# A change to a kernel

A Trainium2 kernel in raw Bass. Each change is traced through the code before it is run; then its result is given, and at the end why.

## The inputs

From the reference program:

~~~python
kernel_name = 'mk_gps_d2_gnn_r16_e1eab3'
~~~

The reference program's inputs, by name, type and shape:

~~~text
x: float32 [3125, 256]
src: int32 [50000]
dst: int32 [50000]
edge_weight: float32 [50000]
L0_gnn_W1: float32 [256, 256]
L0_gnn_b1: float32 [256]
L0_gnn_W2: float32 [256, 256]
L0_gnn_b2: float32 [256]
L0_mix_w_qkv: float32 [768, 256, 5]
L0_mix_bn_gamma: float32 [768]
L0_mix_bn_beta: float32 [768]
L0_mix_w_dw: float32 [768, 1, 5]
L0_mix_w_pw: float32 [768, 32, 1]
L0_mix_w_res: float32 [256, 512, 1]
L0_mix_b_res: float32 [256]
L0_ffn_Wr: float32 [256, 8]
L0_ffn_br: float32 [8]
L0_ffn_W1: float32 [8, 256, 512]
L0_ffn_b1: float32 [8, 512]
L0_ffn_W2: float32 [8, 512, 256]
L0_ffn_b2: float32 [8, 256]
L0_ffn_gamma: float32 [256]
L0_ffn_beta: float32 [256]
L1_gnn_W1: float32 [256, 1024]
L1_gnn_b1: float32 [1024]
L1_gnn_W2: float32 [1024, 256]
L1_gnn_b2: float32 [256]
L1_mix_kln_weight: float32 [8, 1, 32]
L1_mix_kln_bias: float32 [8, 1, 32]
L1_mix_vln_weight: float32 [8, 1, 32]
L1_mix_vln_bias: float32 [8, 1, 32]
L1_ffn_gate_w: float32 [256, 16]
L1_ffn_gate_b: float32 [16]
L1_ffn_w1: float32 [16, 256, 512]
L1_ffn_b1: float32 [16, 512]
L1_ffn_w2: float32 [16, 512, 256]
L1_ffn_b2: float32 [16, 256]
L1_ffn_gamma: float32 [256]
L1_ffn_beta: float32 [256]
~~~

## The kernel

This version passes the check below. Parts that the changes do not touch are left out, as marked.

~~~python
import math
from contextlib import ExitStack
import numpy as np
import concourse.bass as bass
from concourse import mybir
F32 = mybir.dt.float32
I32 = mybir.dt.int32
U32 = mybir.dt.uint32
BF16 = mybir.dt.bfloat16
ALU = mybir.AluOpType
ACT = mybir.ActivationFunctionType
AX = mybir.AxisListType
ds = bass.ds
P = 128
N = 3125
D = 256
KD = D // P
E = 50000
U = 5
T = -(-N // P)
NP = T * P
NI = T // U
TAIL = N - (T - 1) * P
assert T % U == 0
C = 4
GE = C * P
B = 4
G = -(-E // (GE * B)) * B
GB = G // B
W = 96
MAXR = -(-N // W)
NA = NP + P
BIG = 16384.0
CH = U * P
HALF = CH // 2
NCH = NP // CH
TD = 3 * D
KQ = TD // P
HID1 = 1024
# ... lines 40 to 48 stand in the diff
class Asked:
# ... lines 50 to 60 left out
class Chain:
    def __init__(self, engine, semaphore):
        self.engine, self.semaphore = engine, semaphore
        self.before, self.n, self.base = 0, 0, None
    def __call__(self, instruction):
        instruction.then_inc(self.semaphore, 1)
        self.n += 1
        at = self.before + self.n
        self.engine.wait_ge(self.semaphore, at if self.base is None else self.base + at)
    def enter(self, i, per):
        self.before, self.n, self.per, self.base = self.before + self.n, 0, per, i * per
    def leave(self, times):
        assert self.n == self.per, (self.n, self.per)
        self.before, self.n, self.base = self.before + self.per * times, 0, None
def kernel_body(nc, A, out):
    with ExitStack() as ctx:
        def sb(name, shape, dt=F32):
            return ctx.enter_context(nc.sbuf_tensor(name, shape, dt))
        semaphores = {}
        def S(name):
            if name not in semaphores:
# ... lines 82 to 89 stand in the diff
        ones = sb("ones", [P, P])
# ... lines 91 to 108 stand in the diff
        nm = sb("nm", [P, T])
# ... lines 110 to 119 stand in the diff
            for n in sizes:
                found.append(work[:, at:at + n])
                at += n
            assert at <= NWORK, at
# ... lines 124 to 130 stand in the diff
        srow = mflat[0:G, 0:GE].bitcast(I32)
        drow = mflat[0:G, GE:2 * GE].bitcast(I32)
        wrow = mflat[0:G, 2 * GE:3 * GE]
# ... lines 134 to 156 stand in the diff
        gb0 = v3(gb0_, D)
        wr = v3(f0r_[:, 0:KD * E0], E0)
        r0 = v3(f0r_[:, KD * E0:KD * E0 + 10 * E0], E0)
# ... lines 160 to 166 stand in the diff
        kv = v3(kvp_[:, 0:D], P)
        kt1, kt2 = v3(kvp_[:, D:2 * D], P), v3(kvp_[:, 2 * D:3 * D], P)
# ... lines 169 to 180 stand in the diff
            eng.wait_ge(S("stages"), 5 * k)
        def col(ap, t):
            return ap[:, ds(t, 1)]
        def tile_of(ap, t):
            return ap[:, ds(t, 1), :].rearrange("p a b -> p (a b)")
# ... lines 186 to 202 left out
        def root_of(fn, ap, scale=1.0):
# ... lines 204 to 241 left out
                        after(i, u, i * U + u)
# ... lines 243 to 249 stand in the diff
                    a, b = (rs, nm) if table is None else table
                    nc.scalar.activation(tile_of(MB, t), tile_of(X, t), ACT.Identity, bias=col(b, t),
                                         scale=col(a, t)).then_inc(S(s + "_mb"), 1)
# ... lines 253 to 265 left out
        def gather_pool(pool, s, dram, n0, b):
            for q in range(B):
# ... lines 268 to 271 left out
                nc.gpsimd.sem_inc(S("idxs_seen"), 1)
                for j in range(C):
                    nc.gpsimd.indirect_dma_start(
                        out=gath[:, q, j, :], out_offset=None, in_=dram,
                        in_offset=bass.IndirectOffsetOnAxis(ap=idxs[:, q, j:j + 1], axis=0),
# ... lines 277 to 292 left out
        def windows(s, g, h, weighted):
            for j in range(C):
                at = rel[:, ds(g, 1), j:j + 1].rearrange("p a c -> p (a c)")
# ... lines 296 to 354 left out
        def slot(u):
            return PS[:, u % 4, 0:D]
        def slot_free(t, u):
            return t + 1 + {0: 4, 4: 1}.get(u, 0)
        def bank(u):
            return PS[:, u, 0:D]
        def up_pe(pe, s, c, weights, rhs, at0, units):
            for m, w in enumerate(weights):
                for h in range(2):
                    n = m * 2 + h
                    pe.wait_ge(S(s + "_upfree"), at0 + n + 1)
                    for k in range(KD):
                        ins = nc.tensor.matmul(PS[:, 4 + n % 4, 0:HALF], w[k], rhs(k, c * CH + h * HALF),
                                               start=k == 0, stop=k == KD - 1)
                    ins.then_inc(S(s + "_up"), 1)
        def up_act(act, s, c, units, at0, func, bias, into):
            for m in range(units // 2):
                for h in range(2):
                    n = m * 2 + h
                    act.wait_ge(S(s + "_up"), at0 + n + 1)
# ... lines 375 to 396 stand in the diff
            def load(dst, src, name):
                sp.dma_start(dst, src).then_inc(S(name), 16)
            sp.wait_ge(S("padded"), 4)
# ... lines 400 to 408 left out
            sp.wait_ge(S("bd_zero"), 1)
# ... lines 410 to 413 left out
            load(bres_, A["b_res"].partition_broadcast(P), "w_mix")
# ... lines 415 to 420 stand in the diff
            load(brow_[0:1, 0:D], row(A["g0_b1"]), "w_g0")
# ... lines 422 to 427 left out
            sp.wait_ge(S("routed"), 1)
# ... lines 429 to 448 left out
            stage_end(sp, 7)
# ... lines 450 to 472 stand in the diff
            sp.wait_ge(S("out"), 16 * (NI + 1))
        @block.gpsimd
        def _(pool):
# ... lines 476 to 478 left out
            nc.gpsimd.memset(X[:, T - 1, :], 0.0).then_inc(S("padded"), 1)
            nc.gpsimd.memset(bd_, 0.0).then_inc(S("bd_zero"), 1)
            nc.gpsimd.memset(ident[:, :], 0.0).then_inc(S("pool_set"), 1)
            nc.gpsimd.memset(valid[:, :], 1.0).then_inc(S("pool_set"), 1)
            nc.gpsimd.memset(blockones[:, :], 0.0).then_inc(S("pool_set"), 1)
            pool.wait_ge(S("pool_set"), 3)
            nc.gpsimd.affine_select(out=ident[:, :], in_=ident[:, :], compare_op=ALU.not_equal, fill=1.0,
                                    base=0, pattern=[[-1, P]], channel_multiplier=1).then_inc(S("consts"), 1)
            nc.gpsimd.affine_select(out=valid[:, :], in_=valid[:, :], compare_op=ALU.is_ge, fill=0.0,
                                    base=N - 1, pattern=[[-P, T]], channel_multiplier=-1).then_inc(S("consts"), 1)
            for q in range(4):
                pool.wait_ge(S("consts"), q + 2)
                nc.gpsimd.memset(blockones[32 * q:32 * q + 32, 32 * q:32 * q + 32], 1.0).then_inc(S("consts"), 1)
            pool.wait_ge(S("consts"), 6)
            nc.gpsimd.memset(ones[:, :], 1.0).then_inc(S("consts"), 1)
            nc.gpsimd.memset(zeros[:, :], 0.0).then_inc(S("consts"), 1)
# ... lines 495 to 500 stand in the diff
            stage_end(pool, 1)
# ... lines 502 to 507 left out
            stage_end(pool, 6)
# ... lines 509 to 514 stand in the diff
            root_of(fn, rs[:, :])
# ... lines 516 to 520 left out
            ln_tiles_act(act, "l0", scaled=True)
            act.wait_ge(S("gram"), 1)
            nc.scalar.activation(gram, PS[:, 5:7, 0:D], ACT.Copy).then_inc(S("gram_sb"), 1)
# ... lines 524 to 554 left out
            nc.scalar.activation(sc[:, 2, :], sc[:, 1, :], ACT.Sqrt).then_inc(S("m0_n4"), 1)
# ... lines 556 to 562 stand in the diff
                    act.wait_ge(S("n0_mm"), t + 1)
                    nc.scalar.activation(stg[:, u, :, :], XNT[:, :, ds(t * P, P)], ACT.Copy)\
                        .then_inc(S("n0_stg"), 1)
# ... lines 566 to 572 stand in the diff
            root_of(fn, rs[:, :])
            ln_tiles_act(act, "f0")
# ... lines 575 to 578 left out
            nc.scalar.sem_inc(S("f0_upfree"), 4)
# ... lines 580 to 586 left out
            epilogue_act(act, "f0z")
# ... lines 588 to 594 stand in the diff
                act.wait_ge(S("m1_c"), t + 1)
                nc.scalar.activation(csq, zb, ACT.Square).then_inc(S("m1_sq"), 1)
# ... lines 597 to 600 left out
            nc.scalar.sem_inc(S("g1_upfree"), 4)
# ... lines 602 to 606 left out
            root_of(fn, rs[:, :])
# ... lines 608 to 627 stand in the diff
                    ins = nc.tensor.transpose(PS[:, q, j * P:j * P + G], rows[:, j * P:(j + 1) * P], ident[0:G, 0:G])
# ... lines 629 to 631 left out
            nc.tensor.transpose(PS[0:1, 3, P:P + G], gb2[:, 1:2], ident[0:G, 0:G]).then_inc(S("tab_t"), 1)
# ... lines 633 to 637 left out
            ln_tiles_pe(pe, "l0", scaled=True)
# ... lines 639 to 701 left out
            nc.tensor.sem_inc(S("n0_mm"), U)
            pe.wait_ge(S("w_g0"), 16 * 4)
            pe.wait_ge(S("n0_brow"), 1)
            with pe.Fori(0, NI) as i:
                for u in range(U):
# ... lines 707 to 713 stand in the diff
                        nc.tensor.matmul(bank(u), stg[:, u, k, :], w1t[:, k, :], start=False, stop=False)
# ... lines 715 to 718 left out
            ln_tiles_pe(pe, "f0")
# ... lines 720 to 744 left out
            ln_tiles_pe(pe, "l1")
# ... lines 746 to 769 left out
            with pe.Fori(0, NCH) as c:
# ... lines 771 to 773 left out
                for u in range(U):
                    pe.wait_ge(S("g1_dfree"), slot_free(c * U + u, u))
# ... lines 776 to 781 left out
                                               start=False, stop=k == 7)
# ... lines 783 to 789 stand in the diff
                for k in range(KD):
                    ins = nc.tensor.matmul(PS[:, u, D:D + E1], stg2[:, u, k, :], gate[:, k, :],
# ... lines 792 to 826 stand in the diff
            fn = Asked(v, S("asked"), S("answered"))
# ... lines 828 to 833 left out
            v.sem_inc(S("tab_rows"), 2)
            ch(nc.vector.tensor_reduce(out=gb2[:, 1:2], in_=mf, axis=AX.X, op=ALU.max))
# ... lines 836 to 842 stand in the diff
            ch(nc.vector.tensor_copy(base0[:, :], PS[0:1, 3, 0:G]))
# ... lines 844 to 862 left out
            ch(nc.vector.tensor_tensor(lo, lo, n2, ALU.mult))
# ... lines 864 to 870 stand in the diff
            nc.vector.tensor_scalar(sc[:, 7, 0:KD], PS[:, 7, 0:KD], 1.0 / N, None, ALU.mult).then_inc(S("gram_sb"), 1)
# ... lines 872 to 877 left out
            v.sem_inc(S("bn_zz"), 1)
# ... lines 879 to 961 left out
            with v.Fori(0, NI) as i:
# ... lines 963 to 968 left out
                for u in range(U):
# ... lines 970 to 973 left out
                    nc.vector.scalar_tensor_tensor(out=tile_of(MB, t), in0=tile_of(MB, t), scalar=0.2,
                                                   in1=tile_of(MB, t), op0=ALU.mult, op1=ALU.max).then_inc(S("n0_y"), 1)
# ... lines 976 to 984 left out
                ch(ins)
# ... lines 986 to 992 stand in the diff
            nc.vector.tensor_scalar(ysum, ysum, 1.0 / N, None, ALU.mult).then_inc(S("f0_ysum"), 1)
# ... lines 994 to 1024 left out
            v.sem_inc(S("f0_w2s"), 1)
            nc.vector.sem_inc(S("f0_dfree"), U)
            with v.Fori(0, NCH) as c:
                for u in range(U):
                    t = c * U + u
                    v.wait_ge(S("f0_dn"), t + 1 + U)
                    nc.vector.tensor_tensor(tile_of(MB, t), tile_of(MB, t), slot(u), ALU.add)\
# ... lines 1032 to 1038 stand in the diff
            nc.vector.tensor_scalar(rel[:, 0:G, :], rel0[:, :, :], 0.0, None, ALU.add)
# ... lines 1040 to 1049 left out
            ch(nc.vector.tensor_reduce(out=dinvc[:, :], in_=diag, axis=AX.X, op=ALU.add))
# ... lines 1051 to 1057 stand in the diff
            def mixer1_dve(t, q):
                z8 = v3(zb, HC)
                if q == 0:
# ... lines 1061 to 1066 left out
                    nc.vector.tensor_tensor(z8, z8, mean, ALU.subtract).then_inc(S("m1_c"), 1)
# ... lines 1068 to 1103 left out
            nc.vector.sem_inc(S("g1_dfree"), U)
            with v.Fori(0, NCH) as c:
                for u in range(U):
                    t = c * U + u
                    v.wait_ge(S("g1_dn"), t + 1)
                    nc.vector.tensor_copy(stg1[:, u, :, :], XNT[:, :, ds(t * P, P)]).then_inc(S("g1_stg"), 1)
                for u in range(U):
                    t = c * U + u
                    v.wait_ge(S("g1_dn"), t + 1 + U)
                    nc.vector.tensor_tensor(tile_of(X, t), tile_of(X, t), slot(u), ALU.add)\
# ... lines 1114 to 1120 stand in the diff
                nc.vector.tensor_copy(stg2[:, u, :, :], XNT[:, :, ds(t * P, P)]).then_inc(S("f1_stg"), 1)
                v.wait_ge(S("f1_gate"), t + 1 + U)
                nc.vector.tensor_copy(tile_of(lg, t), PS[:, u, D:D + E1]).then_inc(S("f1_lg"), 1)
            ln_tiles_dve(v, "f1", extra=gate_dve)
# ... lines 1125 to 1131 left out
            p1, p2, i1, i2 = (sc[:, k, :] for k in (2, 3, 4, 5))
            fn.ask(nc.vector.tensor_tensor(sc[:, 0, :], top[:, :, 1], top[:, :, 0], ALU.subtract))
            ch(nc.vector.tensor_scalar(p1, sc[:, 1, :], 1.0, None, ALU.add))
            ch(nc.vector.reciprocal(p1, p1))
# ... lines 1136 to 1179 stand in the diff
    from concourse.bass_utils import run_bass_kernel_spmd
# ... lines 1181 to 1183 left out
    def by_partition(v):
        return np.swapaxes(v.reshape(*v.shape[:-1], -1, P), -1, -2)
    laid = {
# ... lines 1187 to 1193 left out
        "f0_w2": a["L0_ffn_W2"], "f0_b2": a["L0_ffn_b2"], "f0_gamma": a["L0_ffn_gamma"], "f0_beta": a["L0_ffn_beta"],
# ... lines 1195 to 1201 stand in the diff
    nc = bacc.Bacc("TRN2", target_bir_lowering=False, num_devices=1)
# ... lines 1203 to 1208 left out
~~~

## The check

Each version is built for the chip and then run in the instruction-level simulator with its race detector on. The run must end, and the outputs must be finite and agree with the reference within bounds. A version can fail by a data race, a semaphore race, a deadlock, NaN or inf, wrong values, a read of memory that it has not written, or a refusal by the build. The simulator fills memory that was never written with NaN and refuses most reads of bytes that still belong to an earlier tile. The race detector takes semaphore waits and drains, with what follows from them, as order. Queue order serves between TensorE's matmuls and transposes, except in the row-tile case below; on another engine it does not order a compute instruction's write after an earlier compute instruction's read, whatever the distance. It also counts as data races, when nothing orders them, two engines on one PSUM bank and 32-partition quadrant, reads included; two matmuls from different row tiles of one tiling mode into one bank and quadrant; and two Pool instructions in which different Q7 cores both read or both write the same 16 partitions, the cores being counted from each operand's start partition. A wait on an engine's compute instruction covers its earlier compute instructions. Most reads of SBUF or PSUM bytes last written under another tensor's name are refused, padding included.

## Change 1, to the kernel above

~~~diff
--- before.py
+++ after.py
@@ -40,9 +40,13 @@
 F0, E0 = 512, 8
 F1, E1 = 512, 16
 TOPK = 2
+TILES1 = (TOPK * N + E1 * (P - 1)) // P
+PAIRS = -(-TILES1 // 2)
+SLOTS = 2 * PAIRS * P
 HC = 32
 HEADS = D // HC
 CAPACITY = float(math.ceil(N * 1.25 / E0))
+NORMS = ("l0", "f0", "f0z", "l1", "f1", "f1z")
 MAXNORM = float(np.float32(1.0 - 1e-5))
 ATANH_MAX = math.atanh(MAXNORM)
 TINY = 1e-30
@@ -82,8 +86,9 @@
                 semaphores[name] = ctx.enter_context(nc.semaphore(name))
             return semaphores[name]
         X = sb("X", [P, T, D])
-        XNT = sb("XNT", [P, KD, NP])
-        ACC = sb("ACC", [P, KD + 1, NA])
+        big = sb("big", [P, KD * NP + (KD + 1) * NA])
+        XNT = big[:, 0:KD * NP].rearrange("p (k n) -> p k n", k=KD)
+        ACC = big[:, KD * NP:KD * NP + (KD + 1) * NA].rearrange("p (k n) -> p k n", k=KD + 1)
         MB = sb("MB", [P, T, D])
         ident = sb("ident", [P, P])
         iota = sb("iota", [P, W])
@@ -91,18 +96,20 @@
         zeros = sb("zeros", [P, P])
         ones16 = sb("ones16", [P, P], BF16)
         blockones = sb("blockones", [P, P])
-        idx = sb("idx", [P, G, C], I32)
-        rel0 = sb("rel0", [P, G, C])
-        rel = sb("rel", [P, G + 1, C])
-        ewt = sb("ewt", [P, G + 1, C])
+        before = sb("before", [P, P])
+        pcol = sb("pcol", [P, 2])
+        tables = sb("tables", [P, 4, (G + 1) * C])
+        def table(k):
+            return tables[:, k, :].rearrange("p (g c) -> p g c", c=C)
+        idx = table(0)[:, 0:G, :].bitcast(I32)
+        rel0 = table(1)[:, 0:G, :]
+        rel = table(2)
+        ewt = table(3)
         base0 = sb("base0", [1, G], I32)
         base = sb("base", [1, G], I32)
         rounds = sb("rounds", [1, 1], I32)
         farthest = sb("farthest", [1, 1])
-        idxs = sb("idxs", [P, B, C], I32)
-        gath = sb("gath", [P, B, C, D])
-        oh = sb("oh", [P, 2, C, W])
-        oh16 = sb("oh16", [P, 2, C, W], BF16)
+        idxs = sb("idxs", [P, U, C], I32)
         st = sb("st", [P, T, 6])
         mv = sb("mv", [P, T, 2])
         rs = sb("rs", [P, T])
@@ -110,10 +117,11 @@
         sc = sb("sc", [P, 8, T])
         valid = sb("valid", [P, T])
         dinvc = sb("dinvc", [P, T])
-        NWORK = 14720
+        NWORK = 20640
         work = sb("work", [P, NWORK])
         PS = ctx.enter_context(nc.psum_tensor("PS", [P, 8, 512], F32))
         xn_dram = nc.dram_tensor("xn_table", (NP, D), F32).ap()
+        xe_dram = nc.dram_tensor("expert_rows", (SLOTS + TOPK * P, D), F32).ap()
         xs_dram = nc.dram_tensor("xs_table", (NP, D), F32).ap()
         def areas(*sizes, start=0):
             at, found = start, []
@@ -124,7 +132,11 @@
             return found
         def v3(ap, b):
             return ap.rearrange("p (a b) -> p a b", b=b)
-        gflat = gath[:, :, :, :].rearrange("p s c d -> p (s c d)")
+        gflat, oh_, oh16_ = areas(B * C * D, 2 * C * W, C * W)
+        gath = gflat.rearrange("p (s c d) -> p s c d", s=B, c=C)
+        oh = oh_.rearrange("p (s c w) -> p s c w", s=2, c=C)
+        oh16 = oh16_.bitcast(BF16).rearrange("p (s c w) -> p s c w", s=2, c=C)
+        GATHER = B * C * D + 3 * C * W
         xb = v3(gflat[:, 0:U * D], D)
         hb = v3(gflat[:, U * D:2 * U * D], D)
         mflat = MB[:, :, :].rearrange("p t d -> p (t d)")
@@ -134,23 +146,23 @@
         sf, df, rf, mf = (mflat[0:G, k * GE:(k + 1) * GE] for k in range(3, 7))
         gb2 = mflat[0:G, 7 * GE:7 * GE + 4]
         H0T_, wc_, bd_, wres_, hh_, ks_, hsq_, ssq_, osq_, oo_, ff_, dw_, bn_, bres_ = areas(
-            KD * NP, KD * TD, KQ * P, 4 * D, 10 * P, 2 * P, KQ * P, KQ * P, 4 * P, 4 * P, 3 * P, KQ, 6 * KQ, D)
+            KD * NP, KD * TD, KQ * P, 4 * D, 10 * P, 2 * P, KQ * P, KQ * P, 4 * P, 4 * P, 3 * P, KQ, 6 * KQ, D, start=GATHER)
         H0T, wc, bd, wres = v3(H0T_, NP), v3(wc_, TD), v3(bd_, P), v3(wres_, D)
         hh = v3(hh_, P)
-        ks, hsq, ssq, osq, oo, ff, bn = (v3(a, P) for a in (ks_, hsq_, ssq_, osq_, oo_, ff_, bn_)) if False else (
+        ks, hsq, ssq, osq, oo, ff, bn = (
             v3(ks_, P), v3(hsq_, P), v3(ssq_, P), v3(osq_, P), v3(oo_, P), v3(ff_, P), v3(bn_, KQ))
         rr = v3(ssq_[:, 0:4 * P], P)
         bng, bnb, bns, bnt, bnu, bnm = (bn[:, i, :] for i in range(6))
         gram = v3(hh_[:, 0:KD * D], D)
-        zz, = areas(KD * TD, start=KD * NP + KD * TD + KQ * P + 4 * D + 10 * P)
+        zz, = areas(KD * TD, start=GATHER + KD * NP + KD * TD + KQ * P + 4 * D + 10 * P)
         zz = v3(zz, TD)
         msum = dw_[:, 0:0]
-        w1t_, w2t_, stg_, ust_, brow_ = areas(KD * D, KD * D, U * D, U * D, 3 * D)
+        w1t_, w2t_, stg_, ust_, brow_ = areas(KD * D, KD * D, U * D, U * D, 3 * D, start=GATHER)
         w1t, w2t = v3(w1t_, D), v3(w2t_, D)
         stg = stg_.rearrange("p (u k n) -> p u k n", u=U, k=KD)
         ust = ust_.rearrange("p (u k n) -> p u k n", u=U, k=KD)
         f0w1_, f0w2_, f0h_, f0b1_, f0row_, gb0_, f0r_ = areas(
-            TOPK * KD * F0, TOPK * 4 * D, TOPK * 4 * CH, TOPK * 4, 3 * D, 2 * D, 200)
+            TOPK * KD * F0, TOPK * 4 * D, TOPK * 4 * CH, TOPK * 4, 3 * D, 2 * D, 200, start=GATHER)
         f0w1 = f0w1_.rearrange("p (e k f) -> p e k f", e=TOPK, k=KD)
         f0w2 = f0w2_.rearrange("p (e k f) -> p e k f", e=TOPK, k=4)
         f0h = f0h_.rearrange("p (e k f) -> p e k f", e=TOPK, k=4)
@@ -160,7 +172,7 @@
         ysum = f0r_[:, 120:122]
         wexp = f0r_[:, 122:124]
         g1w1_, g1w2_, g1h_, g1b1_, g1row_, kvp_, vwb_, kwc_, z_, = areas(
-            KD * HID1, 8 * D, 8 * CH, 8, D, 4 * D, 2 * D, 8, 4 * D)
+            KD * HID1, 8 * D, 8 * CH, 8, D, 4 * D, 2 * D, 8, 4 * D, start=GATHER)
         g1w1, g1w2, g1h = v3(g1w1_, HID1), v3(g1w2_, D), v3(g1h_, CH)
         zb, csq = z_[:, 0:D], z_[:, D:2 * D]
         hst = v3(z_[:, 2 * D:2 * D + 4 * HEADS], HEADS)
@@ -169,12 +181,34 @@
         vwb, vbb = v3(vwb_[:, 0:D], P), v3(vwb_[:, D:2 * D], P)
         stg1 = gflat[:, 0:U * D].rearrange("p (u k n) -> p u k n", u=U, k=KD)
         stg2 = gflat[:, 2 * U * D:3 * U * D].rearrange("p (u k n) -> p u k n", u=U, k=KD)
-        e_w1_, e_w2_, e_h_, e_b1_, e_b2_, gb1_, gate_, grow_, lg_, wt_, top_, topi_ = areas(
-            2 * KD * F1, 2 * 4 * D, 4 * CH, 4 * E1, D, 2 * D, KD * E1, E1, T * E1, T * E1, T * 8, T * 8)
-        e_w1 = e_w1_.rearrange("p (s k f) -> p s k f", s=2, k=KD)
-        e_w2 = e_w2_.rearrange("p (s k f) -> p s k f", s=2, k=4)
-        e_h, gb1, gate = v3(e_h_, CH), v3(gb1_, D), v3(gate_, E1)
-        lg, wt, top, topi = v3(lg_, E1), v3(wt_, E1), v3(top_, 8), v3(topi_, 8).bitcast(U32)
+        e_w1 = big[:, 0:E1 * KD * F1].rearrange("p (e k f) -> p e k f", e=E1, k=KD)
+        e_w2_, = areas(E1 * 4 * D)
+        e_w2 = e_w2_.rearrange("p (e k f) -> p e k f", e=E1, k=4)
+        FREE1 = E1 * 4 * D
+        gate_, grow_ = areas(KD * E1, E1, start=GATHER)
+        gate = v3(gate_, E1)
+        lg_, o1_, o2_, cnt_, rk_, top_, topi_ = areas(*[T * E1] * 5, T * 8, T * 8, start=FREE1)
+        lg, o1, o2, cnt, rk = (v3(a, E1) for a in (lg_, o1_, o2_, cnt_, rk_))
+        top, topi = v3(top_, 8), v3(topi_, 8).bitcast(U32)
+        sct_, = areas(3 * D, start=FREE1 + 5 * T * E1 + 16 * T)
+        sct = v3(sct_, D)
+        NTILE = 2 * PAIRS
+        xs_, xt_, eh_, eht_, ys_, b3_, sel_, eji_, slots_ = areas(
+            2 * D, 2 * D, 2 * F1, 2 * F1, 2 * D, (F1 + D) // 2, P, NTILE, 2 * T, start=FREE1)
+        xs, xt, ys = v3(xs_, D), xt_.rearrange("p (s k n) -> p s k n", s=2, k=KD), v3(ys_, D)
+        eh, eht = v3(eh_, F1), eht_.rearrange("p (s k n) -> p s k n", s=2, k=4)
+        b3 = b3_.bitcast(BF16)
+        sel = v3(sel_.bitcast(BF16), P)
+        eji = eji_.bitcast(I32)
+        slots = v3(slots_.bitcast(I32), T)
+        wide = v3(eh_, E1)
+        nt_, ts_, te_ = (st[:, :, :].rearrange("p a b -> p (a b)")[:, k * E1:(k + 1) * E1] for k in range(3))
+        tflat = tables[:, :, :].rearrange("p a b -> p (a b)")
+        bf_, bg_ = (tflat[:, k * (F1 + D):(k + 1) * (F1 + D)] for k in range(2))
+        ej_ = tflat[:, 2 * (F1 + D):2 * (F1 + D) + NTILE]
+        cmb_, gb1_ = areas(U * TOPK * D, 2 * D)
+        cmb = cmb_.rearrange("p (u k d) -> p u k d", u=U, k=TOPK)
+        gb1 = v3(gb1_, D)
         block = ctx.enter_context(nc.Block())
         def stage_end(eng, k):
             eng.drain().then_inc(S("stages"), 1)
@@ -243,7 +277,7 @@
         def ln_tiles_act(act, s, table=None, scaled=False, free=None):
             nc.scalar.sem_inc(S(s + "_free"), U)
             if table is None:
-                act.wait_ge(S(s + "_nm"), 1)
+                act.wait_ge(S("norms"), NORMS.index(s) + 1)
             with act.Fori(0, NI) as i:
                 for u in range(U):
                     t = i * U + u
@@ -375,22 +409,23 @@
                     nc.scalar.activation(into(m)[:, h * HALF:(h + 1) * HALF], PS[:, 4 + n % 4, 0:HALF], func,
                                          bias=bias(m)).then_inc(S(s + "_upfree"), 1)
         def epilogue_act(act, s):
-            act.wait_ge(S(s + "_nm"), 1)
+            act.wait_ge(S("norms"), NORMS.index(s) + 1)
             with act.Fori(0, NI) as i:
                 for u in range(U):
                     t = i * U + u
                     nc.scalar.activation(tile_of(MB, t), tile_of(MB, t), ACT.Identity, bias=col(nm, t),
-                                         scale=col(rs, t)).then_inc(S(s + "_mbn"), 1)
+                                         scale=col(rs, t)).then_inc(S("mbn"), 1)
         def epilogue_dve(v, ch, s, gb):
             with v.Fori(0, NI) as i:
                 ch.enter(i, 3)
-                v.wait_ge(S(s + "_mbn"), i * U + U)
+                v.wait_ge(S("mbn"), i * U + U + (0 if s == "f0z" else T))
                 mb = MB[:, ds(i * U, U), :]
                 xx = X[:, ds(i * U, U), :]
                 ch(nc.vector.tensor_tensor(mb, mb, gb[:, 0:1, :].to_broadcast((P, U, D)), ALU.mult))
                 ch(nc.vector.tensor_tensor(mb, mb, gb[:, 1:2, :].to_broadcast((P, U, D)), ALU.add))
                 ch(nc.vector.tensor_tensor(xx, xx, mb, ALU.add))
-                v.sem_inc(S(s + "_x"), 1)
+                if s == "f1z":
+                    v.sem_inc(S("x_final"), 1)
             ch.leave(NI)
         @block.sync
         def _(sp):
@@ -415,6 +450,10 @@
             stage_end(sp, 1)
             table_store(sp, "l0", xn_dram)
             stage_end(sp, 2)
+            for h in range(KD):
+                sp.dma_start(xe_dram.rearrange("(t p) d -> p t d", p=P)[:, :, h * P:(h + 1) * P],
+                             zeros[:, :].rearrange("p (t d) -> p t d", t=1)
+                             .to_broadcast((P, SLOTS // P + TOPK, P))).then_inc(S("slots_zero"), 16)
             stage_end(sp, 3)
             load(w1t, A["g0_w1"].rearrange("(k p) o -> p k o", p=P), "w_g0")
             load(w2t, A["g0_w2"].rearrange("(k p) o -> p k o", p=P), "w_g0")
@@ -450,23 +489,24 @@
             stage_end(sp, 8)
             load(gate, A["f1_wg"].rearrange("(k p) e -> p k e", p=P), "w_gate")
             load(grow_[0:1, :], row(A["f1_bg"]), "w_gate")
-            load(e_b1_, A["f1_b1"], "w_f1")
-            load(e_b2_[0:E1, :], A["f1_b2"], "w_f1")
-            load(gb1[:, 0, :], A["f1_gamma"].partition_broadcast(P), "w_f1")
-            load(gb1[:, 1, :], A["f1_beta"].partition_broadcast(P), "w_f1")
-            with sp.Fori(0, E1 // 2) as i:
+            load(bf_[0:E1, 0:F1], A["f1_b1"], "w_gate")
+            load(bf_[0:E1, F1:F1 + D], A["f1_b2"], "w_gate")
+            stage_end(sp, 9)
+            load(e_w1, A["f1_w1"].rearrange("e (k p) f -> p e k f", p=P), "w_f1")
+            load(e_w2, A["f1_w2"].rearrange("e (k p) f -> p e k f", p=P), "w_f1")
+            sp.wait_ge(S("f1_scattered"), 1)
+            with sp.Fori(0, PAIRS + 1) as i:
                 for k in range(2):
-                    e = i * 2 + k
-                    sp.wait_ge(S("f1_wfree"), e + 1)
-                    load(e_w1[:, k, :, :], A["f1_w1"].rearrange("e (k p) f -> e p k f", p=P)[ds(e, 1), :, :, :]
-                         .rearrange("a p k f -> (a p) k f"), f"f1_w{k}")
-                    load(e_w2[:, k, :, :], A["f1_w2"].rearrange("e (k p) f -> e p k f", p=P)[ds(e, 1), :, :, :]
-                         .rearrange("a p k f -> (a p) k f"), f"f1_w{k}")
+                    sp.wait_ge(S("f1_tx"), i * 2 + k + 1)
+                    sp.dma_start(xs[:, k, :], xe_dram[ds((i * 2 + k) * P, P), :]).then_inc(S(f"f1_xs{k}"), 16)
+            stage_end(sp, 10)
+            load(gb1[:, 0, :], A["f1_gamma"].partition_broadcast(P), "w_f1n")
+            load(gb1[:, 1, :], A["f1_beta"].partition_broadcast(P), "w_f1n")
             with sp.Fori(0, NI - 1) as i:
-                sp.wait_ge(S("f1z_x"), i + 1)
+                sp.wait_ge(S("x_final"), i + 1)
                 sp.dma_start(out[0:(T - U) * P, :].rearrange("(t p) d -> p t d", p=P)[:, ds(i * U, U), :],
                              X[:, ds(i * U, U), :]).then_inc(S("out"), 16)
-            sp.wait_ge(S("f1z_x"), NI)
+            sp.wait_ge(S("x_final"), NI)
             sp.dma_start(out[(T - U) * P:(T - 1) * P, :].rearrange("(t p) d -> p t d", p=P),
                          X[:, T - U:T - 1, :]).then_inc(S("out"), 16)
             sp.dma_start(out[(T - 1) * P:N, :], X[0:TAIL, T - 1, :]).then_inc(S("out"), 16)
@@ -495,6 +535,12 @@
             nc.gpsimd.memset(ones16[:, :], 1.0).then_inc(S("consts"), 1)
             nc.gpsimd.iota(iota[:, :], pattern=[[1, W]], base=0, channel_multiplier=0,
                            allow_small_or_imprecise_dtypes=True).then_inc(S("consts"), 1)
+            nc.gpsimd.iota(pcol[:, 0:1], pattern=[[0, 1]], base=0, channel_multiplier=1,
+                           allow_small_or_imprecise_dtypes=True).then_inc(S("consts"), 1)
+            nc.gpsimd.memset(before[:, :], 1.0).then_inc(S("consts"), 1)
+            pool.wait_ge(S("consts"), 12)
+            nc.gpsimd.affine_select(out=before[:, :], in_=before[:, :], compare_op=ALU.is_ge, fill=0.0,
+                                    base=-1, pattern=[[1, P]], channel_multiplier=-1).then_inc(S("consts"), 1)
             nc.gpsimd.memset(rel[:, :, :], -1.0).then_inc(S("consts"), 1)
             nc.gpsimd.memset(ewt[:, :, :], 0.0).then_inc(S("consts"), 1)
             nc.gpsimd.memset(ACC[:, :, :], 0.0).then_inc(S("consts"), 1)
@@ -509,6 +555,45 @@
             gather_pool_all(pool, "g1", xs_dram)
             stage_end(pool, 7)
             stage_end(pool, 8)
+            stage_end(pool, 9)
+            pool.wait_ge(S("slots_zero"), 16 * KD)
+            with pool.Fori(0, T) as t:
+                for k in range(TOPK):
+                    pool.wait_ge(S("f1_sct"), t * TOPK + k + 1)
+                    nc.gpsimd.tensor_copy(idxs[:, k, 0:1], slots[:, k, ds(t, 1)]).then_inc(S("f1_idxs"), 1)
+                    pool.wait_ge(S("f1_idxs"), t * TOPK + k + 1)
+                    pool.sem_inc(S("idxs_seen"), 1)
+                    nc.gpsimd.indirect_dma_start(
+                        out=xe_dram, out_offset=bass.IndirectOffsetOnAxis(ap=idxs[:, k, 0:1], axis=0),
+                        in_=sct[:, k, :], in_offset=None).then_inc(S(f"f1_put{k}"), 16)
+                    pool.wait_ge(S(f"f1_put{k}"), t * 16 + 16)
+                    pool.sem_inc(S("f1_sct_free"), 1)
+            nc.gpsimd.sem_inc(S("f1_scattered"), 1)
+            nc.gpsimd.sem_inc(S("f1_ys_free"), 2)
+            with pool.Fori(0, PAIRS) as i:
+                for k in range(2):
+                    pool.wait_ge(S("f1_ys"), i * 2 + k + 1)
+                    pool.sem_inc(S("idxs_seen"), 1)
+                    nc.gpsimd.dma_start(xe_dram[ds((i * 2 + k) * P, P), :], ys[:, k, :]).then_inc(S(f"f1_out{k}"), 16)
+                for k in range(2):
+                    pool.wait_ge(S(f"f1_out{k}"), i * 16 + 16)
+                    pool.sem_inc(S("f1_ys_free"), 1)
+            stage_end(pool, 10)
+            for k in range(2):
+                pool.wait_ge(S(f"f1_out{k}"), PAIRS * 16)
+            with pool.Fori(0, NI) as i:
+                for u in range(U):
+                    t = i * U + u
+                    pool.wait_ge(S("f1_cmb"), t + 1)
+                    nc.gpsimd.tensor_copy(idxs[:, u, 0:TOPK], slots[:, :, ds(t, 1)].rearrange("p k a -> p (k a)"))\
+                        .then_inc(S("f1_idxs"), 1)
+                    pool.wait_ge(S("f1_idxs"), TOPK * T + t + 1)
+                    pool.sem_inc(S("idxs_seen"), 1)
+                    for k in range(TOPK):
+                        nc.gpsimd.indirect_dma_start(
+                            out=cmb[:, u, k, :], out_offset=None, in_=xe_dram,
+                            in_offset=bass.IndirectOffsetOnAxis(ap=idxs[:, u, k:k + 1], axis=0),
+                        ).then_inc(S(f"f1_got{u}"), 16)
         @block.scalar
         def _(act):
             fn = Asked(act, S("asked"), S("answered"))
@@ -556,7 +641,6 @@
             act.wait_ge(S("m0_n4"), 1)
             fn.give(nc.scalar.activation(sc[:, 3, :], sc[:, 2, :], ACT.Tanh))
             act.wait_ge(S("m0_done"), 1)
-            nc.scalar.sem_inc(S("n0_ps_free"), U)
             with act.Fori(0, NI) as i:
                 for u in range(U):
                     t = i * U + u
@@ -566,7 +650,7 @@
                 for u in range(U):
                     t = i * U + u
                     act.wait_ge(S("n0_y"), t + 1)
-                    nc.scalar.activation(brow_[:, 0:D] if False else hb[:, u, :], tile_of(MB, t), ACT.Square,
+                    nc.scalar.activation(hb[:, u, :], tile_of(MB, t), ACT.Square,
                                          accum_out=col(sc[:, 1, :], t)).then_inc(S("n0_ss"), 1)
             root_of(fn, sc[:, 1, :])
             stage_end(act, 4)
@@ -588,7 +672,7 @@
             stage_end(act, 5)
             root_of(fn, ACC[:, KD, 0:NP])
             root_of(fn, rs[:, :])
-            act.wait_ge(S("l1_tab"), 1)
+            act.wait_ge(S("norms"), NORMS.index("l1") + 1)
             ln_tiles_act(act, "l1", table=(sc[:, 0, :], sc[:, 1, :]))
             stage_end(act, 6)
             with act.Fori(0, T) as t:
@@ -608,20 +692,31 @@
             ln_tiles_act(act, "f1")
             fn.take()
             fn.give(nc.scalar.activation(sc[:, 1, :], sc[:, 0, :], ACT.Exp))
-            act.wait_ge(S("w_f1"), 16 * 4)
-            nc.scalar.sem_inc(S("f1_upfree"), 4)
-            with act.Fori(0, E1 // 2) as i:
+            stage_end(act, 9)
+            with act.Fori(0, T) as t:
+                for k in range(TOPK):
+                    act.wait_ge(S("f1_sct_free"), t * TOPK + k + 1)
+                    act.sem_inc(S("sct_seen"), 1)
+                    nc.scalar.activation(sct[:, k, :], tile_of(MB, t), ACT.Copy).then_inc(S("f1_sct"), 1)
+            act.wait_ge(S("f1_scattered"), 1)
+            def copy_xt(n, k):
+                act.wait_ge(S("f1_tx"), n + 1 + 2)
+                nc.scalar.activation(xt[:, k, :, :], v3(PS[:, k, 0:D], P), ACT.Copy).then_inc(S("f1_xt"), 1)
+            for k in range(2):
+                copy_xt(k, k)
+            with act.Fori(0, PAIRS) as i:
                 for k in range(2):
-                    with act.Fori(0, NCH) as c:
-                        n = (i * 2 + k) * NCH + c
-                        act.wait_ge(S("f1_dn"), n * U + U)
-                        up_act(act, "f1", c, 8, n * 8, ACT.Relu,
-                               lambda m: e_b1_[:, ds((i * 2 + k) * 4 + m, 1)], lambda m: e_h[:, m, :])
+                    act.wait_ge(S("f1_h"), i * 2 + k + 1)
+                    act.wait_ge(S("f1_th"), i * 2 + k + 1)
+                    nc.scalar.activation(eh[:, k, :], PS[:, 2 + k, :], ACT.Relu).then_inc(S("f1_eh"), 1)
+                for k in range(2):
+                    copy_xt(i * 2 + 2 + k, k)
+            stage_end(act, 10)
             root_of(fn, rs[:, :])
             epilogue_act(act, "f1z")
         @block.tensor
         def _(pe):
-            pe.wait_ge(S("consts"), 13)
+            pe.wait_ge(S("consts"), 16)
             for q, rows in enumerate((sf, rf, wrow)):
                 pe.wait_ge(S("tab_rows"), q + 1)
                 for j in range(C):
@@ -707,7 +802,6 @@
                     t = i * U + u
                     pe.wait_ge(S("n0_stg"), t + 1)
                     pe.wait_ge(S("n0_u"), t + 1)
-                    pe.wait_ge(S("n0_y"), t + 1 - U) if False else None
                     pe.wait_ge(S("n0_ps"), t + 1)
                     nc.tensor.matmul(bank(u), ones[0:1, :], brow_[0:1, 2 * D:3 * D], start=True, stop=False)
                     for k in range(KD):
@@ -783,7 +877,7 @@
                     ins.then_inc(S("g1_dn"), 1)
             stage_end(pe, 8)
             nc.tensor.sem_inc(S("f1_gate"), U)
-            pe.wait_ge(S("w_gate"), 32)
+            pe.wait_ge(S("w_gate"), 64)
             def gate_pe(i, u, t):
                 pe.wait_ge(S("f1_stg"), t + 1)
                 ins = nc.tensor.matmul(PS[:, u, D:D + E1], ones[0:1, :], grow_[0:1, :], start=True, stop=False)
@@ -792,35 +886,54 @@
                                            start=False, stop=k == KD - 1)
                 ins.then_inc(S("f1_gate"), 1)
             ln_tiles_pe(pe, "f1", after=gate_pe)
-            nc.tensor.sem_inc(S("f1_b"), U)
-            pe.wait_ge(S("f1_wt"), 1)
-            pe.wait_ge(S("w_f1"), 64)
-            with pe.Fori(0, NI) as i:
-                for u in range(U):
-                    pe.wait_ge(S("f1_wts"), i * U + u + 1)
-                    nc.tensor.transpose(PS[0:E1, 6, 0:P], hb[:, u, 0:E1], ident[:, :]).then_inc(S("f1_wT"), 1)
-                    pe.wait_ge(S("f1_wTs"), i * U + u + 1)
-                    pe.wait_ge(S("f1_b0"), i * U + u + 1)
-                    nc.tensor.matmul(bank(u), stg2[0:E1, u, 0, :], e_b2_[0:E1, :], start=True, stop=True)\
-                        .then_inc(S("f1_b"), 1)
-            pe.wait_ge(S("f1_b0"), T + U)
-            nc.tensor.sem_inc(S("f1_dn"), U)
-            nc.tensor.sem_inc(S("f1_wfree"), 2)
-            with pe.Fori(0, E1 // 2) as i:
-                for s in range(2):
-                    pe.wait_ge(S(f"f1_w{s}"), i * 32 + 32)
-                    with pe.Fori(0, NCH) as c:
-                        n = (i * 2 + s) * NCH + c
-                        up_pe(pe, "f1", c, [[e_w1[:, s, k, m * P:(m + 1) * P] for k in range(KD)] for m in range(4)],
-                              lambda k, at: XNT[:, k, ds(at, HALF)], n * 8, 8)
-                        pe.wait_ge(S("f1_upfree"), n * 8 + 8 + 4)
-                        for u in range(U):
-                            pe.wait_ge(S("f1_dfree"), slot_free(n * U + u, u))
-                            for k in range(4):
-                                ins = nc.tensor.matmul(slot(u), e_h[:, k, u * P:(u + 1) * P], e_w2[:, s, k, :],
-                                                       start=k == 0, stop=k == 3)
-                            ins.then_inc(S("f1_dn"), 1)
-                    pe.drain().then_inc(S("f1_wfree"), 1)
+            pe.wait_ge(S("f1_cnt"), 1)
+            nc.tensor.matmul(PS[:, 5, 0:T * E1], before[:, :], cnt_, start=True, stop=True)
+            nc.tensor.matmul(PS[:, 6, 0:T * E1], ones[:, :], cnt_, start=True, stop=True).then_inc(S("f1_rank"), 1)
+            stage_end(pe, 9)
+            pe.wait_ge(S("w_f1"), 32)
+            pe.wait_ge(S("f1_b3"), 1)
+            def transpose_x(n, k):
+                pe.wait_ge(S(f"f1_xs{k}"), 16 + (n - k) * 8)
+                for m in range(KD):
+                    ins = nc.tensor.transpose(PS[:, k, m * P:(m + 1) * P], xs[:, k, m * P:(m + 1) * P], ident[:, :])
+                ins.then_inc(S("f1_tx"), 1)
+            nc.tensor.sem_inc(S("f1_tx"), 2)
+            nc.tensor.sem_inc(S("f1_th"), 2)
+            nc.tensor.sem_inc(S("f1_y"), 2)
+            for k in range(2):
+                transpose_x(k, k)
+            with pe.Fori(0, PAIRS) as i:
+                for k in range(2):
+                    n = i * 2 + k
+                    pe.wait_ge(S("f1_xt"), n + 1)
+                    pe.wait_ge(S("f1_sel"), n + 1)
+                    e = pe.value_load(eji[0:1, ds(n, 1)], min_val=0, max_val=E1 - 1)
+                    nc.tensor.matmul(PS[:, 2 + k, :], sel[0:96, k, :], b3[0:96, 0:F1], start=True, stop=False)
+                    for m in range(KD):
+                        ins = nc.tensor.matmul(PS[:, 2 + k, :], xt[:, k, m, :],
+                                               e_w1[:, ds(e, 1), m, :].rearrange("p a f -> p (a f)"),
+                                               start=False, stop=m == KD - 1)
+                    ins.then_inc(S("f1_h"), 1)
+                for k in range(2):
+                    n = i * 2 + k
+                    pe.wait_ge(S("f1_eh"), n + 1)
+                    for m in range(4):
+                        ins = nc.tensor.transpose(PS[:, 4 + k, m * P:(m + 1) * P], eh[:, k, m * P:(m + 1) * P], ident[:, :])
+                    ins.then_inc(S("f1_th"), 1)
+                    if k == 0:
+                        for q in range(2):
+                            transpose_x(i * 2 + 2 + q, q)
+                for k in range(2):
+                    n = i * 2 + k
+                    e = pe.value_load(eji[0:1, ds(n, 1)], min_val=0, max_val=E1 - 1)
+                    pe.wait_ge(S("f1_ht"), n + 1)
+                    nc.tensor.matmul(PS[:, 6 + k, 0:D], sel[0:96, k, :], b3[0:96, F1:F1 + D], start=True, stop=False)
+                    for m in range(4):
+                        ins = nc.tensor.matmul(PS[:, 6 + k, 0:D], eht[:, k, m, :],
+                                               e_w2[:, ds(e, 1), m, :].rearrange("p a f -> p (a f)"),
+                                               start=False, stop=m == 3)
+                    ins.then_inc(S("f1_y"), 1)
+            stage_end(pe, 10)
         @block.vector
         def _(v):
             ch = Chain(v, S("dve"))
@@ -836,7 +949,7 @@
             ch(nc.vector.tensor_scalar(gb2[:, 0:1], gb2[:, 0:1], float(N), None, ALU.min))
             v.sem_inc(S("tab_rows"), 1)
             v.wait_ge(S("tab_t"), 4)
-            v.wait_ge(S("consts"), 13)
+            v.wait_ge(S("consts"), 16)
             for q, table in enumerate((idx[:, :, :], rel0[:, :, :], ewt[:, 0:G, :])):
                 ch(nc.vector.tensor_copy(table.rearrange("p g c -> p c g"), v3(PS[:, q, :], P)[:, :, 0:G]))
             ch(nc.vector.tensor_copy(rel[:, 0:G, :], rel0[:, :, :]))
@@ -864,7 +977,7 @@
             ch(nc.vector.scalar_tensor_tensor(out=lo, in0=lo, scalar=1.0, in1=fac, op0=ALU.add, op1=ALU.subtract))
             ch(nc.vector.scalar_tensor_tensor(out=lo, in0=n, scalar=0.05, in1=lo, op0=ALU.is_lt, op1=ALU.mult))
             ch(nc.vector.tensor_tensor(fac, fac, lo, ALU.add))
-            v.sem_inc(S("l0_nm"), 1)
+            v.sem_inc(S("norms"), 1)
             stage_end(v, 1)
             ln_tiles_dve(v, "l0", scaled=fac)
             v.wait_ge(S("gram"), 1)
@@ -986,7 +1099,7 @@
             ch.leave(NI)
             stage_end(v, 4)
             ln_stats(v, ch, fn, X, 1e-5)
-            v.sem_inc(S("f0_nm"), 1)
+            v.sem_inc(S("norms"), 1)
             ln_tiles_dve(v, "f0")
             v.wait_ge(S("f0_free"), T + U)
             ch(nc.vector.tensor_reduce(out=ysum, in_=XNT[:, :, 0:N], axis=AX.X, op=ALU.add))
@@ -1032,7 +1145,7 @@
                         .then_inc(S("f0_dfree"), 1)
             v.wait_ge(S("f0_dfree"), T + U)
             ln_stats(v, ch, fn, MB, 1e-5)
-            v.sem_inc(S("f0z_nm"), 1)
+            v.sem_inc(S("norms"), 1)
             v.wait_ge(S("w_f0n"), 32)
             epilogue_dve(v, ch, "f0z", gb0)
             stage_end(v, 5)
@@ -1051,7 +1164,7 @@
             ln_stats(v, ch, fn, X, 1e-5)
             ch(nc.vector.tensor_tensor(sc[:, 0, :], rs[:, :], dinvc[:, :], ALU.mult))
             ch(nc.vector.tensor_tensor(sc[:, 1, :], nm[:, :], dinvc[:, :], ALU.mult))
-            v.sem_inc(S("l1_tab"), 1)
+            v.sem_inc(S("norms"), 1)
             ln_tiles_dve(v, "l1")
             stage_end(v, 6)
             c1 = Chain(v, S("dve_mix1"))
@@ -1114,7 +1227,7 @@
                         .then_inc(S("g1_dfree"), 1)
             stage_end(v, 8)
             ln_stats(v, ch, fn, X, 1e-5)
-            v.sem_inc(S("f1_nm"), 1)
+            v.sem_inc(S("norms"), 1)
             def gate_dve(i, u, t):
                 v.wait_ge(S("f1_free"), t + 1 + U)
                 v.wait_ge(S("f1_gate"), t + 1)
@@ -1136,44 +1249,93 @@
             ch(nc.vector.tensor_tensor(p2, p1, sc[:, 1, :], ALU.mult))
             ch(nc.vector.tensor_copy(i1, topi[:, :, 0]))
             ch(nc.vector.tensor_copy(i2, topi[:, :, 1]))
-            def over_experts(ap):
+            def by_node(ap):
                 return ap.rearrange("p (t a) -> p t a", a=1).to_broadcast((P, T, E1))
-            io = iota[:, 0:E1].rearrange("p (a e) -> p a e", a=1).to_broadcast((P, T, E1))
-            ch(nc.vector.tensor_tensor(wt, io, over_experts(i1), ALU.is_equal))
-            ch(nc.vector.tensor_tensor(wt, wt, over_experts(p1), ALU.mult))
-            ch(nc.vector.tensor_tensor(lg, io, over_experts(i2), ALU.is_equal))
-            ch(nc.vector.tensor_tensor(lg, lg, over_experts(p2), ALU.mult))
-            ch(nc.vector.tensor_tensor(wt, wt, lg, ALU.add))
-            v.sem_inc(S("f1_wt"), 1)
-            nc.vector.sem_inc(S("f1_b0"), U)
+            def by_expert(ap, n=T):
+                return ap.rearrange("p (a e) -> p a e", a=1).to_broadcast((P, n, E1))
+            for o, i_k in ((o1, i1), (o2, i2)):
+                ch(nc.vector.tensor_tensor(o, by_expert(iota[:, 0:E1]), by_node(i_k), ALU.is_equal))
+                ch(nc.vector.tensor_tensor(o, o, by_node(valid[:, :]), ALU.mult))
+            nc.vector.tensor_tensor(cnt_, o1_, o2_, ALU.add).then_inc(S("f1_cnt"), 1)
+            v.wait_ge(S("f1_rank"), 1)
+            ch(nc.vector.tensor_copy(rk_, PS[:, 5, 0:T * E1]))
+            ch(nc.vector.tensor_copy(cnt_, PS[:, 6, 0:T * E1]))
+            for e in range(E1):
+                ins = nc.vector.tensor_tensor_scan(out=lg[:, :, e], data0=ones[:, 0:T], data1=cnt[:, :, e],
+                                                   initial=0.0, op0=ALU.mult, op1=ALU.add)
+            ch(ins)
+            ch(nc.vector.tensor_scalar(eji_[:, 0:E1].bitcast(I32), lg[:, T - 1, :], 1.0 / P, 0.498, ALU.mult, ALU.add))
+            ch(nc.vector.tensor_copy(nt_, eji_[:, 0:E1].bitcast(I32)))
+            ch(nc.vector.tensor_tensor_scan(out=te_, data0=ones[:, 0:E1], data1=nt_, initial=0.0,
+                                            op0=ALU.mult, op1=ALU.add))
+            ch(nc.vector.tensor_tensor(ts_, te_, nt_, ALU.subtract))
+            ch(nc.vector.tensor_scalar(ts_, ts_, float(P), None, ALU.mult))
+            ch(nc.vector.tensor_tensor(rk_, rk_, lg_, ALU.add))
+            ch(nc.vector.tensor_tensor(rk_, rk_, cnt_, ALU.subtract))
+            ch(nc.vector.tensor_tensor(rk, rk, by_expert(ts_), ALU.add))
+            for k, o in enumerate((o1, o2)):
+                slot_f = sc[:, 4 + k, :]
+                ch(nc.vector.tensor_tensor(o, o, rk, ALU.mult))
+                ch(nc.vector.tensor_reduce(out=slot_f, in_=o, axis=AX.X, op=ALU.add))
+                ch(nc.vector.tensor_scalar(sc[:, 6, :], valid[:, :], -1.0, 1.0, ALU.mult, ALU.add))
+                ch(nc.vector.tensor_scalar(sc[:, 7, 0:1], pcol[:, 0:1], float(SLOTS + k * P), None, ALU.add))
+                ch(nc.vector.scalar_tensor_tensor(out=slot_f, in0=sc[:, 6, :], scalar=sc[:, 7, 0:1], in1=slot_f,
+                                                  op0=ALU.mult, op1=ALU.add))
+            v.wait_ge(S("w_gate"), 64)
+            stage_end(v, 9)
+            for k in range(TOPK):
+                ch(nc.vector.tensor_copy(slots[:, k, :], sc[:, 4 + k, :]))
+            v.sem_inc(S("f1_sct_free"), 2)
+            jj = iota[:, 0:NTILE].rearrange("p (j a) -> p j a", a=1).to_broadcast((P, NTILE, E1))
+            ch(nc.vector.tensor_tensor(wide, by_expert(te_, NTILE), jj, ALU.is_le))
+            ch(nc.vector.tensor_reduce(out=ej_[:, 0:NTILE], in_=wide, axis=AX.X, op=ALU.add))
+            ch(nc.vector.tensor_scalar(ej_[:, 0:NTILE], ej_[:, 0:NTILE], float(E1 - 1), None, ALU.min))
+            ch(nc.vector.tensor_copy(eji[:, 0:NTILE], ej_[:, 0:NTILE]))
+            ch(nc.vector.memset(b3[0:96, :], 0.0))
+            for k in range(3):
+                ch(nc.vector.tensor_copy(b3[32 * k:32 * k + E1, :], bf_[0:E1, :]))
+                if k < 2:
+                    ch(nc.vector.tensor_copy(bg_[0:E1, :], b3[32 * k:32 * k + E1, :]))
+                    ch(nc.vector.tensor_tensor(bf_[0:E1, :], bf_[0:E1, :], bg_[0:E1, :], ALU.subtract))
+            ch(nc.vector.tensor_scalar(pcol[:, 1:2], pcol[:, 0:1], 32.0, -32.0, ALU.is_ge, ALU.mult))
+            ch(nc.vector.tensor_tensor(sc[:, 7, 0:1], pcol[:, 0:1], pcol[:, 1:2], ALU.add))
+            ch(nc.vector.tensor_scalar(pcol[:, 1:2], pcol[:, 0:1], 64.0, -32.0, ALU.is_ge, ALU.mult))
+            ch(nc.vector.tensor_tensor(pcol[:, 1:2], pcol[:, 1:2], sc[:, 7, 0:1], ALU.add))
+            v.sem_inc(S("f1_b3"), 1)
+            v.wait_ge(S("f1_scattered"), 1)
+            with v.Fori(0, PAIRS) as i:
+                for k in range(2):
+                    n = i * 2 + k
+                    v.wait_ge(S("f1_y"), n + 1)
+                    nc.vector.tensor_scalar(sel[0:96, k, :], ej_[0:96, ds(n, 1)].to_broadcast((96, P)),
+                                            pcol[0:96, 1:2], None, ALU.is_equal).then_inc(S("f1_sel"), 1)
+                for k in range(2):
+                    n = i * 2 + k
+                    v.wait_ge(S("f1_th"), n + 1 + 2)
+                    nc.vector.tensor_copy(eht[:, k, :, :], v3(PS[:, 4 + k, :], P)).then_inc(S("f1_ht"), 1)
+                for k in range(2):
+                    n = i * 2 + k
+                    v.wait_ge(S("f1_y"), n + 1 + 2)
+                    v.wait_ge(S("f1_ys_free"), n + 1)
+                    nc.vector.tensor_copy(ys[:, k, :], PS[:, 6 + k, 0:D]).then_inc(S("f1_ys"), 1)
+            stage_end(v, 10)
+            nc.vector.sem_inc(S("f1_cmb"), U)
             with v.Fori(0, NI) as i:
-                for u in range(U):
-                    t = i * U + u
-                    v.wait_ge(S("f1_b"), t + 1)
-                    nc.vector.tensor_copy(hb[:, u, 0:E1], tile_of(wt, t)).then_inc(S("f1_wts"), 1)
-                    v.wait_ge(S("f1_wT"), t + 1)
-                    nc.vector.tensor_copy(stg2[0:E1, u, 0, :], PS[0:E1, 6, 0:P]).then_inc(S("f1_wTs"), 1)
-                for u in range(U):
-                    t = i * U + u
-                    v.wait_ge(S("f1_b"), t + 1 + U)
-                    nc.vector.tensor_tensor(tile_of(MB, t), tile_of(MB, t), bank(u), ALU.add).then_inc(S("f1_b0"), 1)
-            v.wait_ge(S("f1_b0"), T + U)
-            nc.vector.sem_inc(S("f1_dfree"), U)
-            with v.Fori(0, E1 // 2) as i:
-                for s in range(2):
-                    with v.Fori(0, NCH) as c:
-                        for u in range(U):
-                            t = c * U + u
-                            n = (i * 2 + s) * T + t
-                            v.wait_ge(S("f1_dn"), n + 1 + U)
-                            nc.vector.scalar_tensor_tensor(
-                                out=tile_of(MB, t), in0=slot(u),
-                                scalar=wt[:, ds(t, 1), ds(i * 2 + s, 1)].rearrange("p a b -> p (a b)"),
-                                in1=tile_of(MB, t), op0=ALU.mult, op1=ALU.add).then_inc(S("f1_dfree"), 1)
-            v.wait_ge(S("f1_dfree"), E1 * T + U)
+                for k in range(TOPK):
+                    for u in range(U):
+                        t = i * U + u
+                        if k == 0:
+                            v.wait_ge(S(f"f1_got{u}"), i * 32 + 32)
+                        ins = nc.vector.scalar_tensor_tensor(out=tile_of(MB, t), in0=cmb[:, u, k, :],
+                                                             scalar=col((p1, p2)[k], t), in1=tile_of(MB, t),
+                                                             op0=ALU.mult, op1=ALU.add)
+                        ins.then_inc(S("f1_cmb" if k else "f1_cmb0"), 1)
+                    if k == 0:
+                        v.wait_ge(S("f1_cmb0"), i * U + U)
+            v.wait_ge(S("f1_cmb"), T + U)
             ln_stats(v, ch, fn, MB, 1e-5)
-            v.sem_inc(S("f1z_nm"), 1)
-            v.wait_ge(S("w_f1"), 64)
+            v.sem_inc(S("norms"), 1)
+            v.wait_ge(S("w_f1n"), 32)
             epilogue_dve(v, ch, "f1z", gb1)
 def kernel(**inputs):
     import concourse.bacc as bacc
@@ -1195,7 +1357,7 @@
         "g1_w1": a["L1_gnn_W1"], "g1_b1": by_partition(a["L1_gnn_b1"]), "g1_w2": a["L1_gnn_W2"], "g1_b2": a["L1_gnn_b2"],
         "m1_kw": by_partition(a["L1_mix_kln_weight"].reshape(-1)), "m1_kb": by_partition(a["L1_mix_kln_bias"].reshape(-1)),
         "m1_vw": a["L1_mix_vln_weight"].reshape(-1), "m1_vb": a["L1_mix_vln_bias"].reshape(-1),
-        "f1_wg": a["L1_ffn_gate_w"], "f1_bg": a["L1_ffn_gate_b"], "f1_w1": a["L1_ffn_w1"], "f1_b1": by_partition(a["L1_ffn_b1"].reshape(-1)),
+        "f1_wg": a["L1_ffn_gate_w"], "f1_bg": a["L1_ffn_gate_b"], "f1_w1": a["L1_ffn_w1"], "f1_b1": a["L1_ffn_b1"],
         "f1_w2": a["L1_ffn_w2"], "f1_b2": a["L1_ffn_b2"], "f1_gamma": a["L1_ffn_gamma"], "f1_beta": a["L1_ffn_beta"],
     }
     laid = {k: np.ascontiguousarray(v) for k, v in laid.items()}
~~~

### Trace

1. Inventory in diff order.
 - Constants: TILES1, PAIRS, SLOTS, and a NORMS order.
 - XNT and ACC become views of `big`. idx, rel0, rel and ewt become views of `tables`. gath, oh and oh16 move into `work` (NWORK 20640). New: `before`, `pcol`, `xe_dram`, and idxs sized [P,U,C].
 - Work areas shift by GATHER. Expert areas are redrawn.
 - Per-stage norm semaphores merge into `norms` and `mbn`; `f1z_x` becomes `x_final`.
 - SP zero-fills xe_dram, loads all weights, streams xs, and gains stages 9 and 10.
 - Pool: new constants, a scatter loop, a store loop and a gather loop.
 - ACT: sct copies, xt copies, Relu into eh. `n0_ps_free` increment is dropped.
 - PE: rank matmuls in banks 5 and 6, then a paired expert pipeline in banks 0 to 7.
 - DVE: ranks, slots, expert ids, bias split, sel, eht, ys, combine. Host: f1_b1 is no longer transposed.

2. Space. T=25, NP=3200, NA=3328, G=100. Bytes per partition: big 16384 floats = 65536; work 82560; X and MB 51200; tables 4·404·4 = 6464; five [P,P] 2560; ones16 256; iota 384; pcol 8; idxs 80; st 600, mv 200, rs, nm, valid and dinvc 400, sc 800; base0, base, rounds, farthest 808. The sum is 211856. Rounding each up to 32 bytes adds about 272, giving 212128. The Trainium skill's SBUF page leaves about 208 KiB, 212992. It fits narrowly.

3. Areas. GATHER = 4096+768+384 = 5248. The largest old set ends at 5248+14506 = 19754. e_w1 is 16·2·512 = 16384, exactly `big`; e_w2 is also 16384, so FREE1=16384. lg through topi take 2400, and sct ends at 19552. TILES1 = 8282//128 = 64, PAIRS=32, NTILE=64; the xs set takes 4210 and ends at 20594, below 20640. bf_, bg_ and ej_ end at 1600 of 1616.

4. Overlaps in time. Does e_w1 overwrite a live XNT? Its load follows `stage_end(sp, 9)`, after gate_dve and the gate matmuls. bf_ lands in `tables` after stage 8, while the g1 gather precedes Pool's stage 7. sct occupies offsets 2400–3168 past FREE1, over eht and ys; both are written only after `f1_scattered`, which follows every put wait. slots at offset 4160 and b3 at 3584 miss sct. cmb and gb1 lie over e_w2 after stage 10. All five engines reach 9 and 10. Names stay `work`, `big` and `tables` for writer and reader.

5. Constants. consts runs: affine 2, blocks 6, ones 7, zeros 8, ones16 9, iota 10, pcol 11, before 12, affine 13, rel 14, ewt 15, ACC 16. The waits for 12 and 16 match. `before` keeps m-p-1≥0, hence p<m, as an exclusive rank wants.

6. Merged semaphores. DVE increments norms for l0, f0, f0z, l1, f1, f1z in that order; l1 waits for 4. mbn gets 25 in f0z, and f1z adds T. Both agree. Waits on the dropped `n0_ps_free` and `f0z_x`, if any, would stand in left-out lines.

7. Routing values. Bank 5 holds rank within the tile, bank 6 the tile count (400 columns each). lg is the inclusive scan; rk + lg - cnt + 128·(tiles before) is the slot. With count 1, 1/128+0.498 = 0.506 rounds to 1; with 128, 1.498 rounds to 1; with 127, 1.490 rounds to 1, so rounding to nearest gives the ceiling. Invalid nodes go to 8192+128k+p, at most 8447, inside 8448 rows. Expert id counts te ≤ j, clipped to 15. cnt_ is rewritten only after f1_rank. sc rows 4 and 5 are reused after i1 and i2 are consumed; p1 and p2 stay in rows 2 and 3.

8. Scatter. Does anything order DVE's slots before Pool's copy? Pool waits f1_sct from ACT, ACT waited f1_sct_free, and its first 2 come from DVE after the slots copies. At t=0 waits are 1 and 2, met only by DVE; at t=1 the wait for 3 needs Pool's (0,0), which follows f1_put0 ≥ 16. At t=24, k=1 the wait is 50, and 2+48 has arrived. idxs and sct are therefore free, and two increment sources do not mix. slots_zero reaches 32 before Pool starts.

9. Expert pipeline, first trip. PE adds 2 to f1_tx, f1_th and f1_y. SP waits 1, 2 and loads xs; PE waits f1_xs 16, giving f1_tx 3, 4; ACT copies xt at 3, 4. DVE sel waits f1_y 1, 2. PE h raises f1_h 1, 2; ACT waits f1_th 1, 2 and writes eh; PE transposes to th 3, 4; DVE waits 3, 4, eht; PE y gives 3, 4; DVE ys; Pool stores.
 The prefetch of tiles 2, 3 waits f1_xs 32. No cycle appears.

10. Reuse at i=10, n=20. Bank 0 transpose of 22: f1_xt ≥ 21 was awaited, so ACT's read is over. Bank 2: f1_eh of n-2 was awaited. Bank 4: eht of n-2 preceded its y matmul. Bank 6: is the ys read of n-2 over? sel(n) follows that copy on DVE, and PE waits f1_sel; a wait on an engine's compute instruction covers its earlier compute instructions.

11. Last trip. i=31 prefetches 64, 65; SP's 33 trips read rows up to 8448, with f1_tx 65, 66 reached by tile 63. Store of tile n follows its own read through the whole chain, and later reads are of other rows.

12. Operands. `sel[0:96]` and `b3[0:96]` are bf16 with K=96 from partition 0; rows 16–31 of each third are zero by the memset, and pcol 16–31 match no expert. Three bf16 terms rebuild the bias closely. N=512 is one bank, as the skill's PSUM page allows. The first matmul has start, the fp32 ones follow. DVE two-input instructions start at partition 0. value_load follows f1_sel and hence eji.

13. Combine. Pool's f1_cmb wait is met by 5 from DVE, f1_idxs reaches 50+t+1, and got{u} reaches 32 per trip with both DMAs done. At i=1 Pool waits f1_cmb 6, after tile 0's second addition, so cmb and idxs are free. DVE waits f1_cmb0 between its two MB passes. f1_out 512 precedes gathers. Dump rows hold finite MB data.

14. Forecast. No fault was met. The riskiest access is PE's rewrite of banks 6 and 7 while DVE may still copy ys; `pe.wait_ge(S("f1_sel"), n + 1)` closes it. Residual risk lies in the spare SBUF, under 1 KiB, and left-out lines. A pass is expected.

Verdict before the run: it passes the check (chance of passing: 82 in 100).

### Result

The version passed the check.

## Why change 1 passed

A near version failed with a data race:

~~~text
RaceCondition: Single-core race (core 0)
WRITE(idxs) without proper synchronization with prior op READ(idxs) that updates f1_got0 to 16, but this WRITE only waited on f1_got0 >= 0.
Prior Instruction I-924 :  PL DMACopy out=[dt.float32@work_set:[[20640, 128], [1, 256]]] in=[dt.float32@expert_rows_set:[[256, 8448], [1, 256]], dt.int32@idxs_set:[[16, 128], [1, 1]], R[Pool_last_index_922]] queue=qPoolDynamic mode=Copy oob_is_err=True cce_op=AluOpType.bypass single_packet=False ant_dge_precooked=False  update:S[f1_got0]+=16
Current Instruction I-931 :  PL TensorCopy out=[dt.int32@idxs_set:[[16, 128], [1, 2]]] in=[dt.int32@work_set:R[Pool_tmp_936][[20640, 128], [25, 2]]]  update:S[f1_idxs]++1
~~~

From that version to this one:

~~~diff
--- before.py
+++ after.py
@@ -110,5 +110,5 @@
         rounds = sb("rounds", [1, 1], I32)
         farthest = sb("farthest", [1, 1])
-        idxs = sb("idxs", [P, B, C], I32)
+        idxs = sb("idxs", [P, U, C], I32)
         st = sb("st", [P, T, 6])
         mv = sb("mv", [P, T, 2])
@@ -586,5 +586,5 @@
                     t = i * U + u
                     pool.wait_ge(S("f1_cmb"), t + 1)
-                    nc.gpsimd.tensor_copy(idxs[:, 0, 0:TOPK], slots[:, :, ds(t, 1)].rearrange("p k a -> p (k a)"))\
+                    nc.gpsimd.tensor_copy(idxs[:, u, 0:TOPK], slots[:, :, ds(t, 1)].rearrange("p k a -> p (k a)"))\
                         .then_inc(S("f1_idxs"), 1)
                     pool.wait_ge(S("f1_idxs"), TOPK * T + t + 1)
@@ -593,5 +593,5 @@
                         nc.gpsimd.indirect_dma_start(
                             out=cmb[:, u, k, :], out_offset=None, in_=xe_dram,
-                            in_offset=bass.IndirectOffsetOnAxis(ap=idxs[:, 0, k:k + 1], axis=0),
+                            in_offset=bass.IndirectOffsetOnAxis(ap=idxs[:, u, k:k + 1], axis=0),
                         ).then_inc(S(f"f1_got{u}"), 16)
         @block.scalar
@@ -697,4 +697,5 @@
                 for k in range(TOPK):
                     act.wait_ge(S("f1_sct_free"), t * TOPK + k + 1)
+                    act.sem_inc(S("sct_seen"), 1)
                     nc.scalar.activation(sct[:, k, :], tile_of(MB, t), ACT.Copy).then_inc(S("f1_sct"), 1)
             act.wait_ge(S("f1_scattered"), 1)
~~~

The easiest place to break is the combine gather. Each tile's `tensor_copy` fills `idxs` with two row numbers, then two indirect DMAs read them while Pool moves on to the next tile. The only guard before the next copy is `pool.wait_ge(S("f1_cmb"), t + 1)`, and DVE's `nc.vector.sem_inc(S("f1_cmb"), U)` satisfies it for the first five tiles in advance.

The kernel holds because tile u writes `idxs[:, u, 0:TOPK]`, its own entry of `[P, U, C]`. Tile 5 is the first to reuse entry 0. It needs `f1_cmb` 6, which is tile 0's second addition, and DVE waited for `f1_got0` at 32 before either of that tile's additions. Both index reads are then over.

The near version used `idxs[:, 0, 0:TOPK]` for all five tiles. It also lacked `act.sem_inc(S("sct_seen"), 1)`; that line stands in ACT's scatter loop, touches neither `idxs` nor `f1_cmb`, and is not what this message reports. Its message shows a DMA read of `idxs` (I-924, `f1_got0` to 16) followed by a TensorCopy into `idxs` (I-931) that had waited only on `f1_got0 >= 0`. That copy is likely tile 1's in the first trip, whose wait for 2 was already met by the 5. The rule comes from the message. The Trainium skill's DMA page agrees: the completion semaphore is the ordering available. The near version on a chip: not run.

The trace in hindsight. Step 13 decided it: `f1_cmb` 6 comes after tile 0's second addition, so `idxs` and `cmb` are free when reused. It covers reuse in the next trip only. It does not state that the five tiles of one trip use five separate entries, which is the very point the near version breaks. Step 14 named banks 6 and 7 as the riskiest place instead; that closure is sound.



Step 6 left possible waits on dropped semaphores to left-out lines, and step 7 relied on conversion rounding to nearest, which the code does not print. The pass settles both for the simulator, along with step 2's space sum of 212128 bytes against about 208 KiB.

To carry over. When a loop issues indirect DMAs behind a semaphore that was pre-credited for U tiles, check that the index buffer, as well as the data buffer, has U separate entries, and that the wait at reuse implies the old DMAs have completed.
